# A change to a kernel

A Trainium2 kernel in raw Bass for eight cores. Each change is traced through the code before it is run; then its result is given, and at the end why.

## The inputs

From the reference program:

~~~python
kernel_name = 'mk_perceiver_d1_seqx_r4_063c63'
~~~

The reference program's inputs, by name, type and shape, before any split over the cores:

~~~text
x: float32 [4, 256, 256]
ctx_1024: float32 [4, 4096, 256]
mask_BxS2_bf0: bool [4, 4096]
L0_xattn_Wq: float32 [256, 256]
L0_xattn_bq: float32 [256]
L0_xattn_Wkv: float32 [256, 512]
L0_xattn_bkv: float32 [512]
L0_xattn_Wout: float32 [256, 256]
L0_xattn_bout: float32 [256]
L0_attn_Wq: float32 [256, 256]
L0_attn_Wk: float32 [256, 256]
L0_attn_Wv: float32 [256, 256]
L0_attn_Wo: float32 [256, 256]
L0_attn_W_gamma: float32 [16]
L0_attn_b_gamma: float32 [16]
L0_attn_W_lambda: float32 [16]
L0_attn_b_lambda: float32 [16]
L0_ffn_gate_w: float32 [8, 256]
L0_ffn_wg: float32 [8, 128, 256]
L0_ffn_wu: float32 [8, 128, 256]
L0_ffn_wd: float32 [8, 256, 128]
L0_ffn_sg: float32 [128, 256]
L0_ffn_su: float32 [128, 256]
L0_ffn_sd: float32 [256, 128]
~~~

## The kernel

This version passes the check below. Parts that the changes do not touch are left out, as marked.

~~~python
from contextlib import ExitStack
import numpy as np
import concourse.bass as bass
import concourse.mybir as mybir
F32 = mybir.dt.float32
F32R = mybir.dt.float32r
BF16 = mybir.dt.bfloat16
U8 = mybir.dt.uint8
ALU = mybir.AluOpType
ACT = mybir.ActivationFunctionType
AX = mybir.AxisListType
CORES = 8
P = 128
B, T, D = 4, 256, 256
S = 4096
H, HD = 16, 16
NC = D // P
NQ = T // P
OWN = 1
CH = 512
NCH = S // CH
KT = S // P
HP = P // HD
PAIRS = H // 2
HALF = S // 2
STEPS_PAIR = 16
STEPS = PAIRS * STEPS_PAIR
BLOCKS = 2 * NQ * NCH
ROW = 64
AUX = 3
USED = AUX + 3 * HD
K_PARTS = (0, 0, 1)
SLOTS = 6
PROBS = 4
RAW = 2
PARTS = 4
LAG = 2
LOWS = 4
SCALE = HD ** -0.5
LN_EPS = 1e-5
NORM_EPS2 = 1e-24
E, F = 8, 128
GROUPS = E // 2
HPB = 4
SPLIT_PASSES = [(w, t, c) for c in range(NC) for w, t in ((0, 0), (0, 1), (1, 0))]
FIRST_PIECES = [(0, 0, 2), (1, 0, 2), (0, 2, 4), (1, 2, 4), (0, 4, 6), (1, 4, 6), (0, 6, 7), (0, 7, 8), (1, 6, 8)]
CB = 2 * NQ
PRE_MORE = 2
WOVEN = 4 * (NCH - 3) + 4
M_STEPS = STEPS - STEPS_PAIR - 4
def make_units():
    units, steps = [], []
    def add(what, b0, blocks, step):
        units.append((what, b0, blocks))
        steps.append(step)
    first = [(p, b) for p, c0, c1 in FIRST_PIECES for b in range(CB * c0, CB * c1)]
    early = CB * sum(c1 - c0 for _, c0, c1 in FIRST_PIECES[:-1]) + 2 * PRE_MORE
    for pair, b in first[0:early:2]:
        add(pair, b, 2, None)
    left = first[early:]
    left += [(p, b) for p in range(2, PAIRS) for b in range(BLOCKS)]
    turned, at, total = 0, 0, len(left)
    while at < total or turned < PAIRS:
        step = at * M_STEPS // total if at < total else max(M_STEPS, STEPS_PAIR * (turned + 1) + 3)
        wide = len(units) % 2 == 0
        if turned < PAIRS and step >= STEPS_PAIR * (turned + 1) + 3 and (not wide or at == total):
            add("turn", turned, 0, step)
            turned += 1
            continue
        pair, b = left[at]
        n = 2 if wide and at + 1 < total and left[at + 1][0] == pair else 1
        add(pair, b, n, step)
        at += n
    return units, steps
UNITS, UNIT_STEP = make_units()
LAST_UNIT = {p: max(n for n, u in enumerate(UNITS) if u[0] == p) for p in range(PAIRS)}
TURN_UNIT = {u[1]: n for n, u in enumerate(UNITS) if u[0] == "turn"}
PIECE_START = {(p, CB * c0) for p, c0, _ in FIRST_PIECES}
STEP_UNITS = {s: [n for n, at in enumerate(UNIT_STEP) if at == s] for s in range(STEPS + 4)}
PRE_UNITS = UNIT_STEP.count(None)
WARM = {"first": 26, "rows": 2, "between": 2, "lead": 10, "last": 2, "turn": 2, "on": 11, "ln2": 19, "copy": 3, "qv": 8, "ln3": 14}
def build(nc, x, ctxT_in, mask, carry_in, Wq, Wk, Wv, Wout, cols_in, rows_all, AqT, AkT, AvT, AoT, gateT, guT, downT, out):
    with ExitStack() as top:
        sems = {}
        def sem(name):
            if name not in sems:
                sems[name] = top.enter_context(nc.semaphore(name))
            return sems[name]
        def sb(name, shape, dt=F32, scope=top):
            return scope.enter_context(nc.sbuf_tensor(name, shape, dt))
        ps = top.enter_context(nc.psum_tensor("ps", [P, 8, 512], F32))
        x_sb = sb("x_sb", [P, NQ, D])
        ident = sb("ident", [P, P])
        identb = sb("identb", [P, P], BF16)
        stats = sb("stats", [P, NQ, 6])
        mv = sb("mv", [P, NQ, 2])
        veps = sb("veps", [P, NQ])
        rstd = sb("rstd", [P, NQ])
        newt = sb("newt", [P, NQ])
        mhalf = sb("mhalf", [P, NQ])
        head_row = sb("head_row", [P, HP])
        block_mask = sb("block_mask", [P, HP, HD])
        spread = sb("spread", [H, H, HD])
        scratch = ExitStack()
        q_high = [sb(f"q_high{i}", [P, T], F32R, scope=scratch) for i in range(2)]
        scratch.close()
        starts = sb("starts", [P, HPB, P])
        carry = sb("carry", [H, 1])
        bc = sb("bc", [P, 2 * D + 4 * H])
        bv_bc, bout_bc = bc[:, 0:D], bc[:, D:2 * D]
        gl_bc = bc[:, 2 * D:2 * D + 4 * H].rearrange("p (i h) -> p i h", i=4)
        scrap = sb("scrap", [P, 1])
        scratch = ExitStack()
        sxn = sb("sxn", [P, NQ, D], scope=scratch)
        scratch.close()
        wout_sb = sb("wout_sb", [P, NC, D])
        scratch = ExitStack()
        q_cut = [sb(f"q_cut{i}", [P, T], scope=scratch) for i in range(2)]
        scratch.close()
        o_un = sb("o_un", [P, H, NQ, HD + 1])
        region = ExitStack()
        ctx_high = [sb(f"ctx_high{i}", [P, NC, CH], F32R, scope=region) for i in range(PARTS)]
        ctx_low = [sb(f"ctx_low{i}", [P, NC, CH], F32R, scope=region) for i in range(PARTS)]
        region.close()
        late = ExitStack()
        third = [sb(f"kslot{4 + i}", [P, HALF], F32R, scope=late) for i in range(2)]
        aqT = sb("aqT", [P, NC, D], scope=late)
        akT = sb("akT", [P, NC, D], scope=late)
        avT = sb("avT", [P, NC, D], scope=late)
        aoT = sb("aoT", [P, NC, D], scope=late)
        one_head = sb("one_head", [H, H, P], scope=late)
        late.close()
        sb("region", [P, 2 * PARTS * NC * CH])
        keys = ExitStack()
        kp0 = sb("kp0", [P, 2, S], F32R, scope=keys)
# ... lines 136 to 150 left out
        late_p = [sb(f"pT{i}", [P, 4, T], scope=loop) for i in range(2, PROBS)]
        cols = sb("cols", [P, NC + PAIRS + 1], scope=loop)
        bk_col, bq_col, low_col = cols[:, 0:NC], cols[:, NC:NC + PAIRS], cols[:, NC + PAIRS:NC + PAIRS + 1]
        mask_u8 = sb("mask_u8", [KT, P], U8, scope=loop)
        mrow = sb("mrow", [KT, P], scope=loop)
# ... lines 156 to 164 left out
        scratch = ExitStack()
        wqx = sb("wqx", [P, NC, PAIRS * P], scope=scratch)
        scratch.close()
        kslot3 = sb("kslot3", [P, HALF], F32R, scope=loop)
        kslot = [kslot0, kslot1, kslot2, kslot3, *third]
        qall = sb("qall", [P, PAIRS, T], F32R, scope=loop)
        accS = sb("accS", [P, T], scope=loop)
        pm = sb("pm", [P, PAIRS * BLOCKS], scope=loop)
        nm = sb("nm", [P, 2, 2 * NQ], scope=loop)
        mt = sb("mt", [P, 2, NQ, P], scope=loop)
# ... lines 175 to 222 left out
        NCK = 2 * NCH
        FILL = 16 * 2 * len(K_PARTS)
        LATE = (7 + HPB) * 16
        def key_bank(c):
            return 4 if c == 1 else 2
        def unit_bank(n):
            return 6 if n % 2 else 4
        def half_slot(pair, half):
            return (2 * pair + half) % SLOTS
        def low_done(c):
            return (sem("ctx_low_first"), c + 1) if c < LOWS else (sem("ctx_low_rest"), c - LOWS + 1)
        @block.sync
        def _(sp):
            def load_chunk(c):
                if c >= RAW:
                    sp.wait_ge(*low_done(c - RAW))
                sp.dma_start(ctx_raw[c % RAW][:, :, :], ctxT_in[c]).then_inc(sem(f"ctx_loaded{c % RAW}"), 16)
            def key_rows(pair, dst, dst_lo, lo, hi, done):
                g, p0 = divmod(2 * pair, HP)
                for a in range(2):
                    for r, part in enumerate(K_PARTS):
                        row = ROW * a + AUX + HD * r
                        sp.dma_start(dst[row:row + HD, dst_lo:dst_lo + hi - lo].bitcast(F32),
                                     kp[g][p0 + a:P:HP, part, lo:hi].bitcast(F32)).then_inc(done, 16)
            def piece(pair, c0, c1):
                sp.wait_ge(sem("k_low"), NC * c1)
                key_rows(pair, kslot[half_slot(pair, c0 // 4)], c0 * CH % HALF, c0 * CH, c1 * CH, sem(f"piece{pair}_{c0}"))
            def fill(pair, half):
                i = half_slot(pair, half)
                key_rows(pair, kslot[i], 0, half * HALF, (half + 1) * HALF, sem(f"slot_filled{i}"))
            def mask_rows(half):
                sp.wait_ge(sem("slot_ones"), 2 * half + 2)
                for a in range(2):
                    sp.dma_start(kslot[half][ROW * a:ROW * a + 1, :].bitcast(F32).rearrange("o (c k) -> o c k", k=P),
                                 mrow[half * KT // 2:(half + 1) * KT // 2, :]).then_inc(sem(f"aux_rows{half}"), 16)
            def copy_aux(half, i):
                sp.wait_ge(sem(f"aux_rows{half}"), 32)
                for a in range(2):
                    sp.dma_start(kslot[i][ROW * a:ROW * a + AUX, :].bitcast(F32),
                                 kslot[half][ROW * a:ROW * a + AUX, :].bitcast(F32)).then_inc(sem(f"aux_rows{i}"), 16)
# ... lines 263 to 282 left out
            piece(1, 2, 4)
            sp.wait_ge(sem("q_done"), PAIRS)
            mask_rows(1)
            copy_aux(1, 3)
# ... lines 287 to 296 left out
            for dst, src in ((aqT, AqT), (akT, AkT), (avT, AvT), (aoT, AoT)):
                sp.dma_start(dst[:, :, :], src.rearrange("(c p) n -> p c n", p=P)).then_inc(sem("late_loaded"), 16)
            for pair in range(3, PAIRS):
                for half in range(2):
                    sp.wait_ge(sem("s2_done"), STEPS_PAIR * (pair - 3) + STEPS_PAIR // 2 * (half + 1))
                    fill(pair, half)
                if pair == 4:
# ... lines 304 to 320 left out
        def _(pool):
# ... lines 322 to 330 left out
            def slot_ones(half):
                for a in range(2):
                    pool.memset(kslot[half][ROW * a:ROW * a + AUX, :].bitcast(F32), 1.0).then_inc(sem("slot_ones"), 1)
                    pool.wait_ge(sem("slot_ones"), 2 * half + a + 1)
            pool.wait_ge(sem("mt_ones"), 1)
            slot_ones(0)
            def inverse_root(name, n):
                pool.wait_ge(sem(name + "_var"), 1)
                pool.tensor_tensor(rstd[:, 0:n], veps[:, 0:n], mhalf[:, 0:n], ALU.pow).then_inc(sem(name + "_root"), 1)
            def split_low(c):
                pool.wait_ge(sem("ctx_highs"), c + 1)
                if c >= PARTS:
                    pool.wait_ge(sem("v_proj"), 2 * (c - PARTS + 1))
                pool.tensor_tensor(ctx_low[c % PARTS][:, :, :], ctx_raw[c % RAW][:, :, :], ctx_high[c % PARTS][:, :, :].bitcast(F32),
                                   ALU.subtract).then_inc(sem("ctx_low_rest"), 1)
            def query_cut(pair):
                pool.wait_ge(sem("q_high"), pair + 1)
                if pair >= 2:
                    pool.wait_ge(sem("q_done"), pair - 1)
                pool.tensor_scalar(q_cut[pair % 2][:, :], q_high[pair % 2][:, :].bitcast(F32), low_col, 1.0, ALU.mult,
                                   ALU.mult).then_inc(sem("q_cut"), 1)
            pool.wait_ge(sem("wq_loaded"), 16)
            pool.wait_ge(sem("wqx_zero"), 1)
            for r in range(len(K_PARTS)):
                pool.tensor_copy(wqx[:, :, :].rearrange("p c (h e) -> p c h e", e=ROW)[:, :, :, AUX + HD * r:AUX + HD * (r + 1)],
                                 wq_sb[:, :, :].rearrange("p c (h e) -> p c h e", e=HD)).then_inc(sem("wqx_ready"), 1)
# ... lines 357 to 360 left out
            pool.wait_ge(sem("cols_loaded"), 16)
            for pair in range(PAIRS):
                query_cut(pair)
            split_low(4)
            split_low(5)
            pool.wait_ge(sem("q_done"), PAIRS)
            slot_ones(1)
            split_low(6)
# ... lines 369 to 403 left out
            def last_constants():
# ... lines 405 to 415 left out
                pool.memset(ao_pad[:, :, :], 0.0).then_inc(sem("ao_padded"), 1)
            for pair in range(PAIRS):
                split_max(pair)
                if pair == 1:
# ... lines 420 to 426 left out
        def _(pe):
            def transpose(dst, src, idt, **k):
                return pe.matmul(dst, src, idt, start=True, stop=True, is_transpose=True, **k)
            def turn_tiles(name, bank, src):
                for c in range(NC):
                    for t in range(NQ):
                        m = transpose(ps[:, bank, (c * NQ + t) * P:(c * NQ + t + 1) * P], src[:, t, c * P:(c + 1) * P], ident[:, :])
                m.then_inc(sem(name + "_turned"), 1)
            def keep_warm(n, bank):
                for _ in range(n):
                    pe.matmul(ps[:, bank, :], identb[:, :], identb[:, :].unsqueeze(1).broadcast_to([P, 4, P]), start=True, stop=True)
            def project_keys(c, g):
                if g == 0:
                    pe.wait_ge(*low_done(c))
                if c >= 2:
                    pe.wait_ge(sem("k_low"), (1 if c == 2 else 2 * c - 1) + g)
                for n, (wi, ti, dc) in enumerate(SPLIT_PASSES):
                    part = (ctx_high, ctx_low)[ti][c % PARTS]
                    m = pe.matmul(ps[:, key_bank(c) + g, :], wk[wi][:, dc, g * P:(g + 1) * P], part[:, dc, :],
                                  start=n == 0, stop=n == len(SPLIT_PASSES) - 1)
                m.then_inc(sem("k_proj"), 1)
            def project_values(c, half):
                if c == 0:
                    pe.wait_ge(sem("wv_low"), 1)
                else:
                    pe.wait_ge(sem("v_evacuated"), 2 * c - 1 + half)
                for j in range(2):
                    t = 2 * half + j
                    for n, (wi, ti, dc) in enumerate(SPLIT_PASSES):
                        part = (ctx_high, ctx_low)[ti][c % PARTS]
                        m = pe.matmul(ps[:, half, j * D:(j + 1) * D], part[:, dc, t * P:(t + 1) * P], wv[wi][:, dc, :],
                                      start=n == 0, stop=n == len(SPLIT_PASSES) - 1)
                m.then_inc(sem("v_proj"), 1)
            def project_queries(pair):
                if pair >= 2:
                    pe.wait_ge(sem("q_done"), pair - 1)
                for c in range(NC):
                    m = pe.matmul(ps[:, 6 + pair % 2, 0:T], wqx[:, c, pair * P:(pair + 1) * P], sxnT[:, c, :],
                                  start=c == 0, stop=c == NC - 1)
                m.then_inc(sem("q_proj"), 1)
            def max_block(pair, b, bank):
                kc, qt, a = b // 4, b // 2 % 2, b % 2
                rows = slice(ROW * a, ROW * a + USED)
                return pe.matmul(ps[:, bank, :], qall[rows, pair, qt * P:(qt + 1) * P],
                                 kslot[half_slot(pair, kc // 4)][rows, kc % 4 * CH:(kc % 4 + 1) * CH], start=True, stop=True)
            def unit(n):
                what, b0, blocks = UNITS[n]
                bank = unit_bank(n)
                if n >= 2:
                    pe.wait_ge(sem("unit_read"), n - 1)
                else:
                    pe.wait_ge(sem("q_done"), PAIRS)
                if what == "turn":
                    turn_acc(b0, bank)
                    return
                for b in range(b0, b0 + blocks):
                    if (what, b) in PIECE_START:
                        pe.wait_ge(sem(f"piece{what}_{b // CB}"), FILL)
                        pe.wait_ge(sem(f"aux_rows{half_slot(what, b // 16)}"), 32)
                    elif what >= 2 and b % 16 == 0:
                        i = half_slot(what, b // 16)
                        pe.wait_ge(sem(f"slot_filled{i}"), FILL * ((what - 2) // 3 + 1))
                        pe.wait_ge(sem(f"aux_rows{i}"), 32)
                    m = max_block(what, b, bank + b - b0)
                m.then_inc(sem("unit_filled"), 1)
            def turn_acc(pair, bank):
                pe.wait_ge(sem("acc_copied"), pair + 1)
                for qt in range(NQ):
                    m = transpose(ps[:, bank, qt * P:(qt + 1) * P], accS[:, qt * P:(qt + 1) * P], ident[:, :])
                m.then_inc(sem("unit_filled"), 1)
            def turn_max(pair):
                pe.wait_ge(sem("mt_parts"), 2 * pair + 2)
                if pair:
                    pe.wait_ge(sem("exp_done"), STEPS_PAIR * pair - 1)
                else:
                    pe.wait_ge(sem("v_evacuated"), NCK)
                for qt in range(NQ):
                    m = transpose(ps[:, 0, qt * P:(qt + 1) * P], mt[:, pair % 2, qt, :], ident[:, :])
                m.then_inc(sem("mt_turned"), 1)
            def scores(s):
                pair, u = divmod(s, STEPS_PAIR)
                if u == 0:
                    pe.wait_ge(sem("qrow_ready"), 2 * pair + 2)
                if s == 0:
                    pe.wait_ge(sem("v_evacuated"), NCK)
                    pe.wait_ge(sem("k_low"), NCK)
                if s >= 2:
                    pe.wait_ge(sem("exp_done"), s - 1)
                for j in range(2):
                    kt = 2 * u + j
                    for a in range(2):
                        rows = slice(ROW * a, ROW * a + USED)
                        m = pe.matmul(ps[:, 2 * (s % 2) + a, j * T:(j + 1) * T],
                                      kslot[half_slot(pair, kt // 16)][rows, kt % 16 * P:(kt % 16 + 1) * P], qall[rows, pair, :],
                                      start=True, stop=True)
                m.then_inc(sem("s2_done"), 1)
            def weigh(s):
                pair, u = divmod(s, STEPS_PAIR)
                pe.wait_ge(sem("exp_done"), s + 1)
                if s == 0:
                    pe.wait_ge(sem("acc_zero"), 1)
                    pe.wait_ge(sem("v_ones"), 1)
                if u == 0 and pair:
                    pe.wait_ge(sem("acc_copied"), pair)
                for i in range(4):
                    m = pe.matmul(ps[32 * i:32 * i + HD + 1, 7, 0:T], vall[:, 2 * pair + i // 2, 2 * u + i % 2, :],
                                  pT[s % PROBS][:, i, :], start=u == 0, stop=u == STEPS_PAIR - 1, tile_position=(0, 32 * i))
                m.then_inc(sem("pv_done"), 1)
            pe.wait_ge(sem("ident_ready"), 1)
            keep_warm(WARM["first"], 0)
            pe.wait_ge(sem("wk_low"), 1)
            for c in range(2):
                for g in range(NC):
                    project_keys(c, g)
            pe.wait_ge(sem("ident_ready"), 2)
            pe.wait_ge(sem("ln1_normed"), NQ)
            turn_tiles("ln1", 7, sxn)
            pe.wait_ge(sem("wqx_ready"), len(K_PARTS))
            pe.wait_ge(sem("ln1T_ready"), 1)
            project_queries(0)
            project_queries(1)
            project_keys(2, 0)
            project_queries(2)
            project_queries(3)
            project_values(0, 0)
            project_queries(4)
            project_queries(5)
            project_values(0, 1)
            project_queries(6)
            project_queries(7)
            project_keys(2, 1)
            for c in range(3, NCH):
                for i in range(2):
                    project_keys(c, i)
                    project_values(c - LAG, i)
                    unit(4 * (c - 3) + 2 * i)
                    unit(4 * (c - 3) + 2 * i + 1)
            for c in range(NCH - LAG, NCH):
                for i in range(2):
                    project_values(c, i)
                    unit(WOVEN - 4 + 2 * (c - NCH + LAG) + i)
            pe.wait_ge(sem("k_low"), NCK)
            for n in range(WOVEN, PRE_UNITS):
                keep_warm(WARM["between"], 2)
                unit(n)
            keep_warm(WARM["lead"], 2)
            turn_max(0)
            for s in range(0, STEPS + 4, 2):
                boundary = s % STEPS_PAIR == 0 and 0 < s < STEPS
                if boundary:
                    for n in STEP_UNITS[s]:
                        unit(n)
                if s < STEPS:
                    scores(s)
                if not boundary:
                    for n in STEP_UNITS[s]:
                        unit(n)
                if s < STEPS:
                    scores(s + 1)
                for n in STEP_UNITS[s + 1]:
                    unit(n)
                if M_STEPS <= s < STEPS:
                    pe.wait_ge(sem("unit_read"), LAST_UNIT[PAIRS - 1] + 1)
                    for _ in range(WARM["last"]):
                        max_block(PAIRS - 1, 1, 5)
                if 2 <= s <= STEPS:
                    weigh(s - 2)
                    weigh(s - 1)
                if s % STEPS_PAIR == STEPS_PAIR - 2 and s < STEPS - 2:
                    turn_max(s // STEPS_PAIR + 1)
                    keep_warm(WARM["turn"], 1)
            keep_warm(WARM["on"], 3)
            pe.wait_ge(sem("on_ready"), 1)
            turn_tiles("on", 0, on)
            keep_warm(WARM["copy"], 3)
            pe.wait_ge(sem("onT_ready"), 1)
            pe.wait_ge(sem("wout_loaded"), 16)
            for t in range(NQ):
                for c in range(NC):
                    m = pe.matmul(ps[:, 1, t * D:(t + 1) * D], onT[:, c, t * P:(t + 1) * P], wout_sb[:, c, :],
                                  start=c == 0, stop=c == NC - 1)
            m.then_inc(sem("x_proj"), 1)
            keep_warm(WARM["ln2"], 3)
            pe.wait_ge(sem("late_loaded"), LATE)
            pe.wait_ge(sem("ln2_normed"), NQ)
            turn_tiles("ln2", 2, xn2)
            keep_warm(WARM["copy"], 3)
            pe.wait_ge(sem("ln2T_ready"), 1)
            for t in range(NQ):
                for c in range(NC):
                    m = pe.matmul(ps[:, 3, t * D:(t + 1) * D], xn2T[:, c, t * P:(t + 1) * P], akT[:, c, :],
                                  start=c == 0, stop=c == NC - 1)
            m.then_inc(sem("rk_proj"), 1)
            for i, w in enumerate((aqT, avT)):
                for g in range(NC):
                    for c in range(NC):
                        m = pe.matmul(ps[:, 5, (2 * i + g) * P:(2 * i + g + 1) * P], w[:, c, g * P:(g + 1) * P],
                                      xn2T[:, c, OWN * P:T], start=c == 0, stop=c == NC - 1)
            m.then_inc(sem("qv_proj"), 1)
            for c in range(NC):
                m = pe.matmul(ps[:, 4, 0:D], xn2T[:, c, 0:P], avT[:, c, :], start=c == 0, stop=c == NC - 1)
            m.then_inc(sem("vf_proj"), 1)
            def affinity(hg):
                pe.wait_ge(sem("q_placed"), HPB * (hg + 1))
                pe.matmul(ps[:, (0, 1, 6, 7)[hg], :], vT[:, hg // 2, :], qd[:, HPB * hg:HPB * (hg + 1), :],
                          start=True, stop=True).then_inc(sem("affinity"), 1)
            keep_warm(WARM["qv"], 6)
            pe.wait_ge(sem("vT_ready"), 1)
            affinity(0)
            pe.wait_ge(sem("rho_ready"), 1)
            for t in range(NQ):
                m = transpose(ps[0:H, 2, t * P:(t + 1) * P], sm["rho"][:, t * H:(t + 1) * H], ident[:, :])
            m.then_inc(sem("rho_turned"), 1)
            affinity(1)
            pe.wait_ge(sem("rhoT_ready"), 2)
            def decay_rows(hg):
                if hg == 0:
                    pe.wait_ge(sem("rk_squared"), 1)
                if hg == 1:
                    pe.wait_ge(sem("vf_ready"), 1)
                for hh in range(HPB):
                    m = pe.matmul(ps[:, (3, 4, 5, 2)[hg], hh * P:(hh + 1) * P], one_head[:, HPB * hg + hh, :], rho_cut[:, :],
                                  start=True, stop=True)
                m.then_inc(sem("decay_rows"), 1)
            decay_rows(0)
            keep_warm(WARM["rows"], 7)
# ... lines 653 to 701 left out
            m.then_inc(sem("logits"), 1)
            for n, i in enumerate((GROUPS, 0, 1, 2, 3)):
                width = 256 if i == GROUPS else 512
                for c in range(NC):
                    m = pe.matmul(ps[:, (0, 1, 2, 3, 4)[i], 0:width], xn3T[:, c, :], gu[:, c, i * 512:i * 512 + width],
                                  start=c == 0, stop=c == NC - 1)
                m.then_inc(sem("gu_done"), 1)
            def turn_hidden(experts, bank):
                for n, e in enumerate(experts):
                    m = transpose(ps[:, bank, n * P:(n + 1) * P], h_sb[:, e, :], ident[:, :])
                m.then_inc(sem("h_turned"), 1)
            def down(experts):
                for e in experts:
                    m = pe.matmul(ps[:, 7, 0:D], hT[:, e, :], wd[:, e, :], start=e == E, stop=e == E - 1)
                return m
            pe.wait_ge(sem("h_ready"), 1)
            turn_hidden((E,), 5)
            for i in range(GROUPS):
                pe.wait_ge(sem("h_ready"), 2 * i + 3)
                turn_hidden((2 * i, 2 * i + 1), (6, 0, 1, 2)[i])
                if i == 0:
                    pe.wait_ge(sem("logits_read"), 1)
                    pe.wait_ge(sem("hT_ready"), 1)
                    down((E,))
                else:
                    pe.wait_ge(sem("hT_ready"), i + 1)
                    down((2 * i - 2, 2 * i - 1))
# ... lines 729 to 731 left out
        def _(act):
            def copy(dst, src):
                return act.activation(dst, src, ACT.Copy)
            act.dma_start(cols[:, :], cols_in).then_inc(sem("cols_loaded"), 16)
            act.dma_start(wq_sb[:, :, :], Wq).then_inc(sem("wq_loaded"), 16)
            def split_high(c):
                act.wait_ge(sem(f"ctx_loaded{c % RAW}"), 16 * (c // RAW + 1))
                if c >= PARTS:
                    act.wait_ge(sem("v_proj"), 2 * (c - PARTS + 1))
                copy(ctx_high[c % PARTS][:, :, :], ctx_raw[c % RAW][:, :, :]).then_inc(sem("ctx_highs"), 1)
            def key_high(c, g):
                act.wait_ge(sem("k_proj"), 2 * c + g + 1)
                act.activation(kp[g][:, 0, c * CH:(c + 1) * CH], ps[:, key_bank(c) + g, :], ACT.Identity,
                               bias=bk_col[:, g:g + 1]).then_inc(sem("k_high"), 1)
            def values(c, half):
                act.wait_ge(sem("v_proj"), 2 * c + half + 1)
                kt = 4 * c + 2 * half
                copy(vall[:, :, kt:kt + 2, 0:HD].rearrange("p h k e -> p k h e"),
                     ps[:, half, :].rearrange("p (k h e) -> p k h e", k=2, h=H)).then_inc(sem("v_evacuated"), 1)
            def query_high(pair):
                act.wait_ge(sem("q_proj"), pair + 1)
                if pair >= 2:
                    act.wait_ge(sem("q_cut"), pair - 1)
                act.activation(q_high[pair % 2][:, :], ps[:, 6 + pair % 2, 0:T], ACT.Identity,
                               bias=bq_col[:, pair:pair + 1]).then_inc(sem("q_high"), 1)
# ... lines 757 to 793 left out
            def qrow(pair):
                act.wait_ge(sem("mt_turned"), pair + 1)
                for a in range(2):
                    copy(qall[ROW * a:ROW * a + AUX, pair, :], ps[ROW * a:ROW * a + AUX, 0, 0:T]).then_inc(sem("qrow_ready"), 1)
            qrow(0)
            for s in range(STEPS + 2):
                pair, u = divmod(s, STEPS_PAIR)
                if s < STEPS:
                    act.wait_ge(sem("s2_done"), s + 1)
                    if s >= PROBS:
                        act.wait_ge(sem("pv_done"), s - PROBS + 1)
                    act.activation(pT[s % PROBS][:, :, :], ps[:, 2 * (s % 2):2 * (s % 2) + 2, :].rearrange(
                        "p a (j t) -> p (a j) t", j=2), ACT.Exp, scale=SCALE).then_inc(sem("exp_done"), 1)
                if u == 1 and pair >= 1:
                    act.wait_ge(sem("pv_done"), s - 1)
                    if pair >= 2:
                        act.wait_ge(sem("unit_filled"), TURN_UNIT[pair - 2] + 1)
                    copy(accS[:, :], ps[:, 7, 0:T]).then_inc(sem("acc_copied"), 1)
                if u == STEPS_PAIR - 1 and pair + 1 < PAIRS:
                    qrow(pair + 1)
            def turned(name, bank, dst):
                act.wait_ge(sem(name + "_turned"), 1)
                copy(dst[:, :, :], ps[:, bank, :].rearrange("p (c t) -> p c t", c=NC)).then_inc(sem(name + "T_ready"), 1)
            turned("on", 0, onT)
            act.activation(scrap[:, :], ident[:, 0:1], ACT.Sqrt)
            turned("ln2", 2, xn2T)
            act.wait_ge(sem("rk_proj"), 1)
            copy(k_sb[:, :, :], ps[:, 3, :].rearrange("p (q e) -> p q e", q=NQ)).then_inc(sem("rk_ready"), 1)
# ... lines 822 to 826 left out
            act.wait_ge(sem("qT_ready"), 1)
            def place(hg):
                for h in range(HPB * hg, HPB * (hg + 1)):
                    act.activation(qd[:, h, :], qT[:, h // HP, :], ACT.Copy,
                                   scale=head_row[:, h % HP:h % HP + 1]).then_inc(sem("q_placed"), 1)
            act.wait_ge(sem("kn_var"), 1)
            act.activation(sm["t"][:, :], sm["ss"][:, :], ACT.Sqrt).then_inc(sem("kn_sqrt"), 1)
            act.activation(scrap[:, :], ident[:, 0:1], ACT.Exp)
            place(0)
            act.wait_ge(sem("gates"), 2)
            act.activation(sm["eg"][:, :], sm["ug"][:, :], ACT.Exp, scale=-1.0).then_inc(sem("gate_exp"), 1)
            act.activation(sm["el"][:, :], sm["ul"][:, :], ACT.Exp).then_inc(sem("gate_exp"), 1)
            act.wait_ge(sem("vf_proj"), 1)
            copy(v_front[:, :], ps[:, 4, 0:D]).then_inc(sem("vf_ready"), 1)
            place(1)
            act.wait_ge(sem("rho_turned"), 1)
            act.wait_ge(sem("cut_zero"), 1)
            copy(rho_cut[:, 1:P], ps[0:H, 2, P + 1:2 * P]).then_inc(sem("rhoT_ready"), 1)
            copy(rhoT[:, :, :], ps[0:H, 2, 0:T].rearrange("p (q t) -> p q t", q=NQ)).then_inc(sem("rhoT_ready"), 1)
            place(2)
            place(3)
            act.wait_ge(sem("mixed"), 4)
            copy(yT[:, :, :], ps[:, 5, :].rearrange("p (a t) -> p a t", a=4)).then_inc(sem("yT_ready"), 1)
# ... lines 850 to 854 left out
            act.activation(pr[:, :], lg[:, :], ACT.Exp).then_inc(sem("lg_exp"), 1)
            for n, i in enumerate((GROUPS, 0, 1, 2, 3)):
                act.wait_ge(sem("gu_done"), n + 1)
                width = 1 if i == GROUPS else 2
                act.activation(silu[:, 2 * i:2 * i + width, :], ps[:, i, 0:width * F].rearrange("p (e f) -> p e f", e=width),
                               ACT.Silu).then_inc(sem("silu_done"), 1)
            def hidden(experts, bank):
                n = len(experts)
                copy(hT[:, experts[0]:experts[0] + n, :], ps[:, bank, 0:n * P].rearrange("p (e t) -> p e t", e=n)).then_inc(sem("hT_ready"), 1)
            act.wait_ge(sem("h_turned"), 1)
# ... lines 865 to 869 left out
        def _(dve):
            def refine(name, y, v, tmp):
                step = sem(name + "_newton")
                dve.wait_ge(sem(name + "_root"), 1)
                dve.tensor_tensor(tmp, y, y, ALU.mult).then_inc(step, 1)
                dve.wait_ge(step, 1)
                dve.tensor_tensor(tmp, tmp, v, ALU.mult).then_inc(step, 1)
                dve.wait_ge(step, 2)
                dve.tensor_scalar(tmp, tmp, -0.5, 1.5, ALU.mult, ALU.add).then_inc(step, 1)
                dve.wait_ge(step, 3)
                dve.tensor_tensor(y, y, tmp, ALU.mult).then_inc(step, 1)
                dve.wait_ge(step, 4)
            def variance(name, tiles):
                n = len(tiles)
                for i, (src, _) in enumerate(tiles):
                    dve.bn_stats(stats[:, i, :], src).then_inc(sem(name + "_stats"), 1)
                dve.wait_ge(sem(name + "_stats"), n)
                for i in range(n):
                    dve.bn_aggr(mv[:, i, :], stats[:, i, :]).then_inc(sem(name + "_aggr"), 1)
                dve.wait_ge(sem(name + "_aggr"), n)
                dve.tensor_scalar(veps[:, 0:n], mv[:, 0:n, 1], LN_EPS, None, ALU.add).then_inc(sem(name + "_var"), 1)
            def normalise(name, tiles):
                n = len(tiles)
                refine(name, rstd[:, 0:n], veps[:, 0:n], newt[:, 0:n])
                for i, (src, dst) in enumerate(tiles):
                    dve.tensor_scalar(dst, src, mv[:, i, 0:1], rstd[:, i:i + 1], ALU.subtract, ALU.mult).then_inc(sem(name + "_normed"), 1)
            def layer_norm(name, tiles):
                variance(name, tiles)
                normalise(name, tiles)
            def split_low(c):
                dve.wait_ge(sem("ctx_highs"), c + 1)
                dve.tensor_tensor(ctx_low[c][:, :, :], ctx_raw[c % RAW][:, :, :], ctx_high[c][:, :, :].bitcast(F32),
                                  ALU.subtract).then_inc(sem("ctx_low_first"), 1)
            def key_low(c, g):
                cols = slice(c * CH, (c + 1) * CH)
                dve.wait_ge(sem("k_high"), 2 * c + g + 1)
                dve.scalar_tensor_tensor(out=kp[g][:, 1, cols], in0=ps[:, key_bank(c) + g, :], scalar=bk_col[:, g:g + 1],
                                         in1=kp[g][:, 0, cols].bitcast(F32), op0=ALU.add, op1=ALU.subtract).then_inc(sem("k_low"), 1)
            def query(pair):
                dve.wait_ge(sem("q_cut"), pair + 1)
                dve.scalar_tensor_tensor(out=qall[:, pair, :], in0=ps[:, 6 + pair % 2, 0:T], scalar=bq_col[:, pair:pair + 1],
                                         in1=q_cut[pair % 2][:, :], op0=ALU.add, op1=ALU.subtract).then_inc(sem("q_done"), 1)
            def read_unit(n):
                what, b0, blocks = UNITS[n]
                bank = unit_bank(n)
                dve.wait_ge(sem("unit_filled"), n + 1)
                if what == "turn":
                    for a in range(2):
                        m = dve.tensor_reduce(o_un[:, 2 * b0 + a, :, :],
                                              ps[:, bank, 0:T].rearrange("p (q a j c) -> p a q c j", q=NQ, a=2, j=2)[:, a, :, 0:HD + 1, :],
                                              AX.X, ALU.add)
                    m.then_inc(sem("unit_read"), 1)
                    return
                first = what * BLOCKS + b0
                dve.tensor_reduce(pm[:, first:first + blocks], ps[:, bank:bank + blocks, :], AX.X, ALU.max).then_inc(sem("unit_read"), 1)
                if n == LAST_UNIT[what]:
                    dve.wait_ge(sem("unit_read"), n + 1)
                    if what >= 2:
                        dve.wait_ge(sem("mt_parts"), 2 * (what - 1))
                    dve.tensor_reduce(nm[:, what % 2, :], pm[:, what * BLOCKS:(what + 1) * BLOCKS].rearrange("p (c r) -> p r c", r=2 * NQ),
                                      AX.X, ALU.max, negate=True).then_inc(sem("nm_ready"), 1)
            dve.memset(wqx[:, :, :], 0.0).then_inc(sem("wqx_zero"), 1)
            dve.wait_ge(sem("wk_high"), 1)
# ... lines 933 to 942 left out
            dve.wait_ge(sem("mask_loaded"), 16)
            dve.tensor_scalar(mrow[:, :], mask_u8[:, :], -3e38, None, ALU.mult).then_inc(sem("mask_ready"), 1)
            split_low(2)
            key_low(1, 0)
# ... lines 947 to 950 left out
            key_low(2, 0)
            for pair in range(2, PAIRS):
                query(pair)
            key_low(2, 1)
            dve.wait_ge(sem("bc_loaded"), 32)
            dve.tensor_tensor(x_sb[:, :, :], x_sb[:, :, :], bout_bc.unsqueeze(1).broadcast_to([P, NQ, D]),
                              ALU.add).then_inc(sem("xb_ready"), 1)
            for c in range(3, NCH):
                for i in range(2):
                    key_low(c, i)
                    read_unit(4 * (c - 3) + 2 * i)
                    read_unit(4 * (c - 3) + 2 * i + 1)
            for n in range(4 * (NCH - 3), PRE_UNITS):
                read_unit(n)
            dve.wait_ge(sem("unit_read"), PRE_UNITS)
            dve.memset(ps[:, 7, :], 0.0).then_inc(sem("acc_zero"), 1)
            for n in range(PRE_UNITS, len(UNITS)):
                read_unit(n)
            o_q = o_un[:, :, :, :].rearrange("p h q c -> p q h c")
            dve.wait_ge(sem("unit_read"), len(UNITS))
            dve.reciprocal(rden[:, :, :], o_q[:, :, :, HD]).then_inc(sem("rden_ready"), 1)
            dve.wait_ge(sem("rden_ready"), 1)
            dve.tensor_tensor(on[:, :, :].rearrange("p q (h e) -> p q h e", h=H), o_q[:, :, :, 0:HD],
                              rden[:, :, :].unsqueeze(3).broadcast_to([P, NQ, H, HD]), ALU.mult).then_inc(sem("on_mean"), 1)
            dve.wait_ge(sem("on_mean"), 1)
            dve.tensor_tensor(on[:, :, :], on[:, :, :], bv_bc.unsqueeze(1).broadcast_to([P, NQ, D]), ALU.add).then_inc(sem("on_ready"), 1)
            dve.memset(rho_cut[:, 0:1], 0.0).then_inc(sem("cut_zero"), 1)
            dve.wait_ge(sem("x_proj"), 1)
            dve.wait_ge(sem("xb_ready"), 1)
            dve.tensor_tensor(x_sb[:, :, :], ps[:, 1, :].rearrange("p (q e) -> p q e", q=NQ), x_sb[:, :, :], ALU.add).then_inc(sem("x1_ready"), 1)
            dve.wait_ge(sem("x1_ready"), 1)
            layer_norm("ln2", [(x_sb[:, t, :], xn2[:, t, :]) for t in range(NQ)])
            step_n = {}
            def chain(name, ins):
                step_n[name] = step_n.get(name, 0) + 1
                ins.then_inc(sem(name), 1)
                dve.wait_ge(sem(name), step_n[name])
# ... lines 988 to 990 left out
            dve.wait_ge(sem("rk_ready"), 1)
            dve.tensor_reduce(sm["ks"][:, :], heads(k_sb[:, :, :]), AX.X, ALU.add).then_inc(sem("k_sums"), 1)
            dve.wait_ge(sem("rk_squared"), 1)
            dve.tensor_reduce(sm["ss"][:, :], heads(ksq[:, :, :]), AX.X, ALU.add).then_inc(sem("k_sums"), 1)
            dve.wait_ge(sem("k_sums"), 2)
            dve.tensor_scalar(sm["ss"][:, :], sm["ss"][:, :], NORM_EPS2, None, ALU.max).then_inc(sem("kn_var"), 1)
            dve.wait_ge(sem("kn_sqrt"), 1)
            dve.reciprocal(sm["rn"][:, :], sm["t"][:, :]).then_inc(sem("kn_root"), 1)
# ... lines 999 to 1003 left out
            dve.wait_ge(sem("gate_parts"), 2)
            dve.tensor_tensor(hv(sm["ug"]), hv(sm["ug"]), gate(1), ALU.add).then_inc(sem("gates"), 1)
            dve.tensor_tensor(hv(sm["ul"]), hv(sm["ul"]), gate(3), ALU.add).then_inc(sem("gates"), 1)
            dve.wait_ge(sem("gate_exp"), 2)
            chain("gate", dve.tensor_scalar(sm["den"][:, :], sm["eg"][:, :], 1.0, None, ALU.add))
            chain("gate", dve.scalar_tensor_tensor(out=sm["den"][:, :], in0=sm["el"][:, :], scalar=1.0, in1=sm["den"][:, :],
                                                   op0=ALU.add, op1=ALU.mult))
            dve.reciprocal(sm["rho"][:, :], sm["den"][:, :]).then_inc(sem("rho_ready"), 1)
            dve.wait_ge(sem("rho_ready"), 1)
            chain("gate", dve.tensor_scalar(sm["t"][:, :], sm["rho"][:, :], -1.0, 1.0, ALU.mult, ALU.add))
            chain("gate", dve.tensor_tensor(sm["kscale"][:, :], sm["t"][:, :], sm["rn"][:, :], ALU.mult))
            tok_heads = lambda t, q: t[:, q, :].rearrange("p (h e) -> p h e", h=H)
            def scale_keys(q):
                return dve.tensor_tensor(tok_heads(kk, q), tok_heads(k_sb, q),
                                         sm["kscale"][:, q * H:(q + 1) * H].unsqueeze(2).broadcast_to([P, H, HD]), ALU.mult)
            scale_keys(OWN).then_inc(sem("kk_ready"), 1)
            dve.wait_ge(sem("rhoT_ready"), 2)
            dve.tensor_copy(to_end[:, 0:1], carry[:, :]).then_inc(sem("products"), 1)
            dve.tensor_tensor_scan(to_end[:, 1:P], rhoT[:, 0, 0:P - 1], zeros[:, 0:P - 1], carry[:, :], ALU.mult, ALU.add).then_inc(sem("products"), 1)
            dve.tensor_tensor_scan(since[:, :], rhoT[:, OWN, :], zeros[:, :], 1.0, ALU.mult, ALU.add).then_inc(sem("products"), 1)
            flat = lambda t: t.rearrange("p h t -> p (h t)")
            def scan(hg):
                dve.wait_ge(sem("decay_rows"), hg + 1)
                dve.tensor_tensor_scan(flat(dec[hg][:, :, :]), ps[:, (3, 4, 5, 2)[hg], :], flat(starts[:, :, :]), 0.0,
                                       ALU.mult, ALU.add).then_inc(sem("scan_done"), 1)
            def weight(hg):
                dve.wait_ge(sem("affinity"), hg + 1)
                dve.wait_ge(sem("scan_done"), hg + 1)
                dve.tensor_tensor(flat(dec[hg][:, :, :]), flat(dec[hg][:, :, :]), ps[:, (0, 1, 6, 7)[hg], :], ALU.mult).then_inc(sem("weighted"), 1)
# ... lines 1033 to 1050 left out
            dve.wait_ge(sem("y_proj"), 1)
            dve.tensor_tensor(x_sb[:, OWN, :], ps[:, 2, 0:D], x_sb[:, OWN, :], ALU.add).then_inc(sem("x2_ready"), 1)
            dve.wait_ge(sem("x2_ready"), 1)
            layer_norm("ln3", [(x_sb[:, OWN, :], xn3[:, :])])
            dve.wait_ge(sem("logits"), 1)
            dve.tensor_copy(lg[:, :], ps[:, 7, 0:E]).then_inc(sem("logits_read"), 1)
            dve.wait_ge(sem("logits_read"), 1)
            chain("route", dve.tensor_reduce(mx1[:, :], lg[:, :], AX.X, ALU.max))
            dve.tensor_scalar(lg[:, :], lg[:, :], mx1[:, :], None, ALU.subtract).then_inc(sem("lg_shifted"), 1)
            dve.wait_ge(sem("lg_exp"), 1)
            chain("route", dve.tensor_reduce(sum1[:, :], pr[:, :], AX.X, ALU.add))
            chain("route", dve.reciprocal(sum1[:, :], sum1[:, :]))
            chain("route", dve.tensor_scalar(pr[:, :], pr[:, :], sum1[:, :], None, ALU.mult))
            other = pr[:, :].unsqueeze(1).broadcast_to([P, E, E])
            own = pr[:, :].unsqueeze(2).broadcast_to([P, E, E])
# ... lines 1066 to 1068 left out
            chain("route", dve.tensor_tensor(tie[:, :, :], tie[:, :, :], lower[:, :, :], ALU.mult))
            chain("route", dve.tensor_tensor(ahead[:, :, :], ahead[:, :, :], tie[:, :, :], ALU.add))
            chain("route", dve.tensor_reduce(rank[:, :], ahead[:, :, :], AX.X, ALU.add))
            chain("route", dve.scalar_tensor_tensor(out=cw[:, :], in0=rank[:, :], scalar=1.5, in1=pr[:, :], op0=ALU.is_lt, op1=ALU.mult))
            dve.wait_ge(sem("silu_done"), 1)
# ... lines 1074 to 1080 left out
            dve.wait_ge(sem("down_done"), 1)
            dve.tensor_tensor(out_sb[:, :], ps[:, 7, 0:D], x_sb[:, OWN, :], ALU.add).then_inc(sem("out_ready"), 1)
def kernel(x, ctx_1024, mask_BxS2_bf0, L0_xattn_Wq, L0_xattn_bq, L0_xattn_Wkv, L0_xattn_bkv, L0_xattn_Wout, L0_xattn_bout,
           L0_attn_Wq, L0_attn_Wk, L0_attn_Wv, L0_attn_Wo, L0_attn_W_gamma, L0_attn_b_gamma, L0_attn_W_lambda, L0_attn_b_lambda,
# ... lines 1085 to 1092 left out
    tiles = lambda w: w.reshape(NC, P, -1).transpose(1, 0, 2)
    cols = np.zeros((P, NC + PAIRS + 1), np.float32)
    cols[:, 0:NC] = bkv[spread_heads].reshape(NC, P).T
    for i in range(2):
        cols[ROW * i, NC:NC + PAIRS] = 1.0
        for r in range(len(K_PARTS)):
            cols[ROW * i + AUX + HD * r:ROW * i + AUX + HD * (r + 1), NC:NC + PAIRS] = np.asarray(L0_xattn_bq).reshape(PAIRS, 2, HD)[:, i].T
        cols[ROW * i + AUX + HD:ROW * i + AUX + 2 * HD, NC + PAIRS] = 1.0
    shared = {
        "Wq": a(tiles(np.asarray(L0_xattn_Wq))), "Wk": a(tiles(Wkv[:, spread_heads])), "Wv": a(tiles(Wkv[:, D:])),
# ... lines 1103 to 1107 left out
        "gateT": a(np.asarray(L0_ffn_gate_w).T), "guT": a(np.concatenate(gu, axis=1)),
        "downT": a(np.concatenate([np.asarray(L0_ffn_wd).transpose(0, 2, 1), np.asarray(L0_ffn_sd).T[None]])),
    }
    xs, cs, ms = np.asarray(x), np.asarray(ctx_1024), np.asarray(mask_BxS2_bf0)
    maps = []
    for core in range(CORES):
        b, half = divmod(core, 2)
        front, own = xs[b, 0:P][::-1], xs[b, half * P:(half + 1) * P]
        maps.append({"x": a(tiles(np.concatenate([front, own]))),
                     "ctxT": a(cs[b].T.reshape(NC, P, NCH, CH).transpose(2, 1, 0, 3)), "mask": a(ms[b]),
                     "carry": np.full((H, 1), half, np.float32), **shared})
    nc = bacc.Bacc("TRN2", target_bir_lowering=False)
    args = [nc.dram_tensor(f"in_{n}", v.shape, mybir.dt.from_np(v.dtype), kind="ExternalInput").ap()
            for n, v in ((n, maps[0][n]) for n in ("x", "ctxT", "mask", "carry", *shared))]
    o = nc.dram_tensor("own_out", (P, D), F32, kind="ExternalOutput").ap()
    build(nc, *args, o)
    r = run_bass_kernel_spmd(nc, [{f"in_{n}": v for n, v in m.items()} for m in maps], core_ids=list(range(CORES)))
    halves = [r.results[core]["own_out"] for core in range(CORES)]
    return np.stack([np.concatenate(halves[2 * b:2 * b + 2]) for b in range(B)])
~~~

## The check

Each version is built for the chip and then run in the instruction-level simulator with its race detector on. The run must end, and the outputs must be finite and agree with the reference within bounds. A version can fail by a data race, a semaphore race, a deadlock, NaN or inf, wrong values, a read of memory that it has not written, or a refusal by the build. The simulator fills memory that was never written with NaN and refuses most reads of bytes that still belong to an earlier tile.

## Change 1, to the kernel above

~~~diff
--- before.py
+++ after.py
@@ -47,37 +47,46 @@
 CB = 2 * NQ
 PRE_MORE = 2
 WOVEN = 4 * (NCH - 3) + 4
-M_STEPS = STEPS - STEPS_PAIR - 4
+M_STEPS = 114
 def make_units():
-    units, steps = [], []
-    def add(what, b0, blocks, step):
-        units.append((what, b0, blocks))
-        steps.append(step)
+    units, places = [], []
     first = [(p, b) for p, c0, c1 in FIRST_PIECES for b in range(CB * c0, CB * c1)]
     early = CB * sum(c1 - c0 for _, c0, c1 in FIRST_PIECES[:-1]) + 2 * PRE_MORE
     for pair, b in first[0:early:2]:
-        add(pair, b, 2, None)
+        units.append((pair, b, 2))
+        places.append(None)
     left = first[early:]
     left += [(p, b) for p in range(2, PAIRS) for b in range(BLOCKS)]
-    turned, at, total = 0, 0, len(left)
-    while at < total or turned < PAIRS:
-        step = at * M_STEPS // total if at < total else max(M_STEPS, STEPS_PAIR * (turned + 1) + 3)
+    turned, at = 0, 0
+    def add(step, spot):
+        nonlocal turned, at
         wide = len(units) % 2 == 0
-        if turned < PAIRS and step >= STEPS_PAIR * (turned + 1) + 3 and (not wide or at == total):
-            add("turn", turned, 0, step)
+        due = turned < PAIRS and step >= min(STEPS_PAIR * (turned + 1) + 4, STEPS + 2)
+        if due and (not wide or at == len(left)):
+            units.append(("turn", turned, 0))
             turned += 1
-            continue
-        pair, b = left[at]
-        n = 2 if wide and at + 1 < total and left[at + 1][0] == pair else 1
-        add(pair, b, n, step)
-        at += n
-    return units, steps
-UNITS, UNIT_STEP = make_units()
+        elif at < len(left):
+            pair, b = left[at]
+            n = 2 if wide and at + 1 < len(left) and left[at + 1][0] == pair else 1
+            units.append((pair, b, n))
+            at += n
+        else:
+            return
+        places.append((step, spot))
+    for step in range(0, STEPS + 4, 2):
+        add(step, "scores")
+        add(step, "both")
+        if at < len(left) * (step + 2) // M_STEPS:
+            add(step, "weighed")
+        if step % STEPS_PAIR == STEPS_PAIR - 2 and step < STEPS - 2:
+            add(step, "turned")
+    return units, places
+UNITS, UNIT_PLACE = make_units()
 LAST_UNIT = {p: max(n for n, u in enumerate(UNITS) if u[0] == p) for p in range(PAIRS)}
+LAST_BLOCKS = LAST_UNIT[PAIRS - 1]
 TURN_UNIT = {u[1]: n for n, u in enumerate(UNITS) if u[0] == "turn"}
 PIECE_START = {(p, CB * c0) for p, c0, _ in FIRST_PIECES}
-STEP_UNITS = {s: [n for n, at in enumerate(UNIT_STEP) if at == s] for s in range(STEPS + 4)}
-PRE_UNITS = UNIT_STEP.count(None)
+PRE_UNITS = UNIT_PLACE.count(None)
 WARM = {"first": 26, "rows": 2, "between": 2, "lead": 10, "last": 2, "turn": 2, "on": 11, "ln2": 19, "copy": 3, "qv": 8, "ln3": 14}
 def build(nc, x, ctxT_in, mask, carry_in, Wq, Wk, Wv, Wout, cols_in, rows_all, AqT, AkT, AvT, AoT, gateT, guT, downT, out):
     with ExitStack() as top:
@@ -532,6 +541,10 @@
                     m = pe.matmul(ps[32 * i:32 * i + HD + 1, 7, 0:T], vall[:, 2 * pair + i // 2, 2 * u + i % 2, :],
                                   pT[s % PROBS][:, i, :], start=u == 0, stop=u == STEPS_PAIR - 1, tile_position=(0, 32 * i))
                 m.then_inc(sem("pv_done"), 1)
+            def units_at(step, spot):
+                for n, place in enumerate(UNIT_PLACE):
+                    if place == (step, spot):
+                        unit(n)
             pe.wait_ge(sem("ident_ready"), 1)
             keep_warm(WARM["first"], 0)
             pe.wait_ge(sem("wk_low"), 1)
@@ -572,28 +585,24 @@
             keep_warm(WARM["lead"], 2)
             turn_max(0)
             for s in range(0, STEPS + 4, 2):
-                boundary = s % STEPS_PAIR == 0 and 0 < s < STEPS
-                if boundary:
-                    for n in STEP_UNITS[s]:
-                        unit(n)
                 if s < STEPS:
                     scores(s)
-                if not boundary:
-                    for n in STEP_UNITS[s]:
-                        unit(n)
+                units_at(s, "scores")
                 if s < STEPS:
                     scores(s + 1)
-                for n in STEP_UNITS[s + 1]:
-                    unit(n)
-                if M_STEPS <= s < STEPS:
-                    pe.wait_ge(sem("unit_read"), LAST_UNIT[PAIRS - 1] + 1)
+                units_at(s, "both")
+                if s < STEPS and UNIT_PLACE[LAST_BLOCKS][0] < s:
+                    pe.wait_ge(sem("unit_read"), LAST_BLOCKS + 1)
                     for _ in range(WARM["last"]):
                         max_block(PAIRS - 1, 1, 5)
                 if 2 <= s <= STEPS:
                     weigh(s - 2)
+                units_at(s, "weighed")
+                if 2 <= s <= STEPS:
                     weigh(s - 1)
                 if s % STEPS_PAIR == STEPS_PAIR - 2 and s < STEPS - 2:
                     turn_max(s // STEPS_PAIR + 1)
+                    units_at(s, "turned")
                     keep_warm(WARM["turn"], 1)
             keep_warm(WARM["on"], 3)
             pe.wait_ge(sem("on_ready"), 1)
~~~

### Trace

1. The diff, hunk by hunk.
 - `M_STEPS` goes from 128-16-4 = 108 to 114.
 - `make_units` now places each unit at a pair (step, spot), with spots "scores", "both", "weighed" and "turned", instead of computing a step from `at`. This decides which unit gets which index, and so its PSUM bank (4/5 even, 6 odd), `TURN_UNIT`, `LAST_UNIT` and the new `LAST_BLOCKS`.
 - `units_at` is a new helper on PE.
 - The main PE loop issues units after `scores(s)`, after `scores(s + 1)`, between the two `weigh` calls, and after `turn_max`. The boundary case goes.
 - The bank 5 warm-up is gated by `UNIT_PLACE[LAST_BLOCKS][0] < s`.

2. Constants. STEPS = 128, BLOCKS = 32, CB = 4. `early` = 4*14 + 4 = 60, so 30 units of two blocks have place None and PRE_UNITS = 30. `left` holds 64-60 = 4 blocks of pair 1, then 6*32 = 192, in total 196. Pair p (p >= 2) ends at index 4 + 32*(p-1): pair 2 at 36, pair 7 at 196. `units` and `places` each get one entry on both branches, because `return` comes before the append of a place. The lists stay aligned.

3. Are issue order and index order equal on PE? `make_units` calls add in the order scores, both, weighed, turned, and the loop calls `units_at` in that same order. DVE reads units in index order. In `unit(n)`, `pe.wait_ge(sem("unit_read"), n - 1)` means units 0..n-2 are read, so the previous unit of the same parity has left its banks. Even units use 4 and 5, odd units use 6. A turn takes bank 6 when narrow. Turns after all blocks may be wide and use bank 4, which the same wait protects.

4. Can a turn be issued before its accumulator copy can happen? Turn 0 is due at step 20, and ACT copies at s = 17 after `pv_done` 16. That comes from `weigh(15)`, issued in iteration 16. ACT reaches s = 17 once `scores(17)` is issued, also in iteration 16. Turn 7 is due at min(132, 130) = 130. `act` runs s = 129 and waits `pv_done` 128, from `weigh(127)` in iteration 128. Turn 6 is due at 116. For `copy(accS...)` of pair 2 at s = 33, turn 0 is already issued. All eight turns fit.

5. Key slots. `fill(pair, half)` waits `s2_done` 16*(pair-3)+8*(half+1). Pair 7 half 1 wants 80, while block index 164+16 = 180 comes near step 104. Pair 3 half 0 wants 8 and index 36 comes at step 20. These waits are met by scores already issued.

6. The wait that ties units to `turn_max`: `turn_max(pair)` begins with `pe.wait_ge(sem("mt_parts"), 2 * pair + 2)`. On DVE, `nm_ready` for a pair is incremented only under `if n == LAST_UNIT[what]`, after the pair's last unit is read. The body of `split_max` is left out, but `nm` is the row maximum that the `mt` parts for the pair must come from, and DVE's `mt_parts` wait of 2*(what-1) shows two parts per pair. So all of pair p's units must be issued before `turn_max(p)`, at s = 16p-2. For pair 7 that is iteration 110, and index 196 must be reached in spots scores, both or weighed of step 110. Is it?

7. Running `make_units` by hand, with the target 196*(step+2)//114 for the third add. A wide add takes 2, a narrow add takes 1.
 - Step 0: wide, narrow, at 3; target 3, no third add.
 - Step 2: wide, but `left[4]` is pair 2, so n = 1, at 4; narrow 5; 5 < 6, so weighed adds 2, at 7.
 - Steps 4 and 6: at 10, 13. Step 8: 16 < 17, at 17. Step 10: 20. Step 12: 23 < 24, at 25. Step 14: 28, then turned 29.
 - Step 16: 32. Step 18: 35. Step 20: wide gives one block (36, pair edge), the narrow spot is turn 0, 36 < 37, at 38.
 - Step 30: 54 < 55, at 56, turned 57. Pair 2 needed 36 before `turn_max(2)`; met.
 - Step 36: turn 1, at 65. Step 46: 82, then 83; pair 3 needed 68; met.
 - Step 52: turn 2, at 93. Step 62: 111, then 112; pair 4 needed 100; met.
 - Step 68: turn 3, at 120. Step 78: 137, then 138; pair 5 needed 132; met.
 - Step 84: turn 4, at 148. Step 94: 163, 164, and 164 < 165 gives 166, then 167. Pair 6 needed 164; met.
 - Step 96: 170. Step 98: 173. Step 100: 175 with turn 5, target 175. Step 102: 178. Step 104: 181 < 182, at 183, next is narrow. Step 106: 184, 186. Step 108: 187, 189, target 189, no third.
 - Step 110: 190, 192, target 196*112//114 = 192, no third.

8. So `turn_max(7)` is reached with 192 of 196 blocks issued. Of pair 7, blocks 28 to 31 are missing. One goes at (110, "turned"), which PE issues only after `turn_max(7)`. Step 112 adds two and one, reaching 196 at (112, "both"), which is `LAST_BLOCKS`. A slip of one block in the hand count would not help: the target only asks for 192 at step 110, and two plain adds bring three blocks per iteration, so a lead of four is out of reach. The old placement had its last block at step at most 195*108//196 = 107, ahead of iteration 110.

9. The cycle: PE waits in `turn_max(7)` for `mt_parts` 16. Pool needs `nm_ready` for pair 7. DVE waits `unit_filled` for a unit of pair 7 that PE has not issued. PE would issue it after the wait. Could the pool produce parts without that maximum? Its wait lines are left out, but `nm[:, 1, :]` for pair 7 does not exist until DVE reads the last unit; skipping that wait would have been a race in the passing version too. ACT then stalls in `qrow(7)`, and nothing else increments `mt_parts`.

10. Remaining places. The bank 5 warm-up follows `unit_read` of `LAST_BLOCKS + 1`, and later units are turns on banks 4 or 6, so nothing reads bank 5 later. A unit between two `weigh` calls touches banks 4 to 6, while `weigh` writes bank 7. Its full-array matmul sits between tiled matmuls on other banks, and the Trainium skill's TensorE page keeps matmuls in program order. No new fault there.

11. Weighing: the stall at iteration 110 depends only on static placement, so it occurs on every schedule, and no earlier access was found unordered. The forecast is a deadlock at `turn_max(7)`, with the unseen `split_max` wait as the only reservation.

Verdict before the run: it deadlocks (chance of passing: 4 in 100).

### Result

The version deadlocked.

~~~text
DeadlockException: Deadlock detected!
simulate(): machine quiescent with 10 timeline(s) still parked — deadlock:
  Core 0: PE waits for PL, PL waits for DVE, DVE waits for PE.
  Core 0: PE is stuck at I-2468 (EventSemaphore, just before kernel.py:438): mt_parts (Sem157) is 14 and must be >= 16. PL I-413 (TensorCopy, kernel.py:389) would add 1, but comes 1 instruction after I-412, where PL is stuck; 1 more instruction would add to it.
  Core 0: PL is stuck at I-412 (EventSemaphore, just before kernel.py:389): nm_ready (Sem158) is 7 and must be >= 8. DVE I-3957 (TensorReduce, kernel.py:938) would add 1, but comes 4 instructions after I-3950, where DVE is stuck.
  Core 0: DVE is stuck at I-3950 (TensorReduce, kernel.py:933): unit_filled (Sem173) is 163 and must be >= 164. PE I-2472 (Matmult, kernel.py:479) would add 1, but comes 3 instructions after I-2468, where PE is stuck; 4 more instructions would add to it.
  Core 0: ACT is stuck at I-3386 (Activation, kernel.py:743): mt_turned (Sem161) is 7 and must be >= 8. PE I-2470 (Matmult, kernel.py:438) would add 1, but comes 2 instructions after I-2468, where PE is stuck.
  Core 0: SP is stuck at I-266 (DMACopy, kernel.py:327): out_
~~~

## Trying a fix

Steps 6 to 9 found this: PE stands in turn_max(7) with mt_parts 14 of 16, Pool at nm_ready 7 of 8, DVE at unit_filled 163 of 164. M_STEPS = 114 sets it off. A repair must place block 196 before step 110's turn_max; 110 does, keeping the spots.

~~~diff
--- before.py
+++ after.py
@@ -48,5 +48,5 @@
 PRE_MORE = 2
 WOVEN = 4 * (NCH - 3) + 4
-M_STEPS = 114
+M_STEPS = 110
 def make_units():
     units, places = [], []
~~~

Counted by hand, blocks reach 173 in step 94, 189 in step 104, 192 in step 106 and 196 at (108, "weighed"), before turn_max(7). Pairs 2 to 6 also end before their turn_max. Bank 5 warm-ups start at step 110, and their reads of qall precede turn_max(7) on PE. Turn 6 takes bank 4, turn 7 bank 6. What remains is a fault past step 110 that the deadlock hid. Chance of passing: 89 in 100.

The patched version passed the check.

The pass confirms that the placement with `M_STEPS = 110` ends no pair's units behind its own `turn_max`. It cures the cycle and keeps the four spots, but gives up most of the longer spread: `M_STEPS` rises from 108 to 110 and not to 114. It was not run on a chip. "their reads of qall precede turn_max(7)" holds for iteration 110 only: the warm-ups of iterations 112 to 126 follow it, and the `qrow_ready` wait in `scores(112)` orders them.

## Why change 1 failed

The rule comes from the code: a pair's last block must stand before that pair's `turn_max` on PE, because DVE gives `nm_ready` only after reading the pair's last unit. Before the change `at * M_STEPS // total` with 108 put the last block at step 107 at the latest, ahead of iteration 110.

A chip would hang as well: the waits can never be met (not run).

The trace in hindsight. The forecast was right, by the real cause. Steps 6 to 9 decided it, and their placement agrees with a recount.

Step 10 is false where it says "nothing reads bank 5 later": `copy(yT[:, :, :], ps[:, 5, :]...)` reads that bank, after later matmuls have written it. It also calls a unit's matmul full-array, but `max_block` contracts only `USED` = 51 rows, from partition 0 or 64. Steps 1 and 3 give odd units bank 6 alone. That holds from unit 30 on, but the first 30 units have two blocks each, so their odd ones fill banks 6 and 7. None of these slips touches the verdict.

Steps 6 and 9 rested on the left-out `split_max` wait. The message settles it: the pool is stuck on `nm_ready`. The pass of the patched version settles the turns, `accS` and the unit between the two `weigh` calls for the simulator only.

To carry over. When a static schedule of work units is changed, compute by hand where the last unit of each group lands, and compare it with the place on the same engine of the wait that needs that unit's result.
